# A change to a kernel

A Trainium2 kernel in raw Bass for eight cores. Each change is traced through the code before it is run; then its result is given, and at the end why.

## The inputs

From the reference program:

~~~python
kernel_name = 'mk_early_fusion_embed_d1_tok_img768_r4_5ec75c'
~~~

The reference program's inputs, by name, type and shape, before any split over the cores:

~~~text
x: float32 [32, 3, 96, 96]
x_txt: int32 [32, 128]
mask_BS_i1_0: int32 [32, 128]
L0_tok_gamma: float32 [3840]
L0_tok_beta: float32 [3840]
L0_tok_W: float32 [3840, 192]
L0_tok_b: float32 [192]
L0_txt_emb_word: float32 [8000, 192]
L0_txt_emb_pos: float32 [1024, 192]
L0_txt_emb_ln_s: float32 [192]
L0_txt_emb_ln_b: float32 [192]
L0_txt_Wq: float32 [4, 192, 192]
L0_txt_bq: float32 [4, 192]
L0_txt_Wk: float32 [4, 192, 192]
L0_txt_bk: float32 [4, 192]
L0_txt_Wv: float32 [4, 192, 192]
L0_txt_bv: float32 [4, 192]
L0_txt_Wo: float32 [4, 192, 192]
L0_txt_bo: float32 [4, 192]
L0_txt_ln1_s: float32 [4, 192]
L0_txt_ln1_b: float32 [4, 192]
L0_txt_W1: float32 [4, 192, 768]
L0_txt_b1: float32 [4, 768]
L0_txt_W2: float32 [4, 768, 192]
L0_txt_b2: float32 [4, 192]
L0_txt_ln2_s: float32 [4, 192]
L0_txt_ln2_b: float32 [4, 192]
L0_attn_Wi: float32 [192, 384]
L0_attn_bi: float32 [384]
L0_attn_Wconv: float32 [192, 4]
L0_attn_bconv: float32 [192]
L0_attn_Wdt: float32 [192, 192]
L0_attn_bdt: float32 [192]
L0_attn_WB: float32 [192, 3072]
L0_attn_bB: float32 [3072]
L0_attn_WC: float32 [192, 3072]
L0_attn_bC: float32 [3072]
L0_attn_A_log: float32 [192, 16]
L0_attn_D: float32 [192]
L0_attn_Wo: float32 [192, 192]
L0_attn_bo: float32 [192]
L0_ffn_slot_params: float32 [192, 8, 4]
L0_ffn_scale: float32 []
L0_ffn_W_down: float32 [8, 192, 24]
L0_ffn_b_down: float32 [8, 24]
L0_ffn_W_up: float32 [8, 24, 192]
L0_ffn_b_up: float32 [8, 192]
~~~

## The kernel

This version passes the check below. Parts that the changes do not touch are left out, as marked.

~~~python
from contextlib import ExitStack
import numpy as np
import concourse.bass as bass
from concourse import mybir
ALU = mybir.AluOpType
ACT = mybir.ActivationFunctionType
AX = mybir.AxisListType
F32 = mybir.dt.float32
BF16 = mybir.dt.bfloat16
F16 = mybir.dt.float16
I32 = mybir.dt.int32
P = 128
# ... lines 13 to 17 left out
S = 128
# ... lines 19 to 21 left out
NH = 12
DH = D // NH
# ... lines 24 to 29 left out
MASKED = -2.0 ** 50
# ... lines 31 to 34 left out
Q_SCALE = DH ** -0.5 / W_SCALE
SLOTS = 32
# ... lines 37 to 40 left out
ROW_GROUP = (1, 3, 0, 2)
# ... lines 42 to 134 left out
class SsmWeights:
# ... lines 136 to 144 left out
    def stage_buffers(self, sb):
        self.stage = sb("stage", [P, self.N_BUF, 3, self.COLUMNS])
        self.high = sb("high", [P, self.N_BUF, self.COLUMNS], F16)
    def piece(self, i):
        name, w = (("wB", self.wB), ("wC", self.wC))[i // (self.N_PIECES // 2)]
        c = i % (self.N_PIECES // 2) * self.COLUMNS
        return name, w, slice(c, c + self.COLUMNS)
    def load(self, sp, i):
        name, _, at = self.piece(i)
        w, st = self.io[name][:, at], self.stage[:, i % self.N_BUF]
# ... lines 155 to 161 left out
    def make_high(self, act, i):
        _, w, at = self.piece(i)
        self.wait_loaded(act, i)
        self.nc.scalar.mul(w[:, 0, at], self.stage[:, i % self.N_BUF, 0], W_SCALE)
        self.nc.scalar.mul(w[:, 2, at], self.stage[:, i % self.N_BUF, 1], W_SCALE)
        self.nc.scalar.mul(self.high[:, i % self.N_BUF], self.stage[:, i % self.N_BUF, 2], self.low_scale[:, 0:1]).then_inc(self.high_done, 1)
    def make_low(self, dve, i, part):
        _, w, at = self.piece(i)
        dve.wait_ge(self.high_done, i + 1)
        st, vector = self.stage[:, i % self.N_BUF], self.nc.vector
        if part == 0:
            vector.scalar_tensor_tensor(w[:, 1, at], st[:, 0], W_SCALE, w[:, 0, at], ALU.mult, ALU.subtract)
        else:
            vector.scalar_tensor_tensor(w[:, 3, at], st[:, 2], W_SCALE, self.high[:, i % self.N_BUF], ALU.mult, ALU.subtract).then_inc(self.low_done, 1)
def text_encoder(nc, io, sem, H, consts, weights, ssm_weights, small, key_bias, f_h, image_placed):
    ident, ident_bf, half, q_scale = (consts[k] for k in ("ident", "ident_bf", "half", "q_scale"))
    with ExitStack() as ctx:
# ... lines 179 to 182 left out
        xT16 = sb("xT16", [P, 2, 4, S], F16)
        v_sb = sb("v_sb", [P, 2, NH // 2, 3 * DH])
        ones_v = sb("ones_v", [P, 3 * DH])
        oT0, oT1 = sb("oT0", [P, S]), sb("oT1", [D1 + 1, S])
        log_den = sb("log_den", [P, 2, S])
        r_den0, r_den1 = sb("r_den0", [P, S]), sb("r_den1", [D1, S])
        xres = sb("xres", [P, 2, D])
        stats = sb("stats", [P, 6])
        mv = sb("mv", [P, 2, 2])
        rstd = sb("rstd", [P, 2])
        var_eps = sb("var_eps", [P, 2])
        h_b2 = sb("h_b2", [P, B, D])
        score = psum("txt_scores", [P, 4, 512])
        bank = [score[:, i] for i in range(4)] + [psum(f"txt_bank{i}", [P, 512]) for i in range(4, 8)]
        q16, q_masked = sb("q16", [P, 2, 3, S], F16), sb("q_masked", [P, 3, S], F16)
        q_valid = sb("q_valid", [P, 2, 3, S], F16)
        k16 = sb("k16", [P, 2, 2, 3, S], F16)
        neg_max = sb("neg_max", [P, 4, 3])
        shift = sb("shift", [P, 4, 3, S], BF16)
        probsT = sb("probsT", [P, 4, 3, S])
        fT, fT16 = sb("fT", [P, 2, NF * S]), sb("fT16", [P, 2, 2, NF * S], F16)
        row_max, no_key = sb("row_max", [P, B]), sb("no_key", [P, B], BF16)
        valid = sb("valid", [P, B, S], F16)
        pad_row, ones_row = sb("pad_row", [1, B, S], BF16), sb("ones_row", [1, P], BF16)
        s_const = sem("txt_constants_set")
        s_nk, s_nkp, s_valid = sem("no_key_steps"), sem("no_key_spread"), sem("valid_done")
        s_xT, s_xh, s_xl = sem("xT_done"), sem("xT_high"), sem("xT_low")
        s_sc, s_max, s_shift, s_scT, s_exp = sem("scores_done"), sem("max_done"), sem("shift_done"), sem("scoresT_done"), sem("exp_done")
        s_q, s_kv = sem("q_done"), sem("kv_done")
        s_kh, s_qh = sem("k_high"), sem("q_high")
        s_qe, s_ke, s_qv = sem("q_copied"), sem("k_copied"), sem("q_valid_done")
        s_pv, s_rd, s_rl, s_oTe = sem("pv_done"), sem("reciprocal_steps"), sem("last_reciprocal"), sem("oT_done")
        s_wo, s_xadd, s_st, s_stat = sem("wo_done"), sem("attn_added"), sem("attn_bn"), sem("attn_stats")
        s_h, s_pc, s_hb = sem("attn_h_written"), sem("attn_pool_steps"), sem("h_with_b2")
        s_ag, f_ag = sem("attn_aggr"), sem("ffn_aggr")
        f_1, f_g, f_2 = sem("ffn1_done"), sem("gelu_done"), sem("ffn2_done")
        f_c, f_st, f_stat = sem("ffn_added"), sem("ffn_bn"), sem("ffn_stats")
        f_pc = sem("ffn_pool_steps")
        f_fh, f_fl = sem("gelu_high"), sem("gelu_low")
        GELU_HALVES = ((0, 512), (512, NF * S))
        LAST = B - 1
        def attn_nth(g):
            return 2 * B * (g // B) + g % B
        def ffn_nth(w):
            return 2 * B * (w // B) + B + w % B
        def ffn1_banks(w):
            first, second = ((5, 0), (1, 2), (3, 4), (1, 2))[w % B]
            return bank[first][:, 0:512], bank[second][:, 0:256]
        def ffn2_out(w):
            return bank[0 if w % B == 1 else 6][:, 0:D]
        with nc.Block() as block:
            @block.sync
            def _(sp):
                def load_attn(l):
                    sp.wait_ge(weights.attn_low_done, l)
                    weights.load_attn(sp, l)
                def load_ffn(l):
                    sp.wait_ge(weights.ffn_low_done, l)
                    weights.load_ffn(sp, l)
                def load_rows(l):
                    sp.wait_ge(s_h, B * (l - 1) + 1)
                    weights.load_attn_rows(sp, l)
                    sp.wait_ge(f_h, B * l + 1)
# ... lines 246 to 252 stand in the diff
                for l in range(1, L):
                    if l + 1 < L:
                        load_attn(l + 1)
                    ssm_weights.load(sp, 2 * l)
                    load_rows(l)
                    if l + 1 < L:
                        load_ffn(l + 1)
                    ssm_weights.load(sp, 2 * l + 1)
                small.wait_late(sp)
                sp.wait_ge(image_placed, 16 * B)
            @block.tensor
            def _(pe):
                def x_transposed(n, u, added):
                    if n:
                        pe.wait_ge(s_xl, n)
                    if added:
                        pe.wait_ge(s_xadd, added)
                    nc.tensor.transpose(bank[7][:, 0:S], H[:, u, 0:P], ident[:])
                    nc.tensor.transpose(bank[7][0:D1, S:2 * S], H[:, u, P:D], ident[:]).then_inc(s_xT, 1)
                def attn_x_transposed(g):
                    l, u = divmod(g, B)
                    pe.wait_ge(f_h, g + 1 if l else B)
                    x_transposed(attn_nth(g), u, l * B)
                def ffn_x_transposed(w):
                    l, u = divmod(w, B)
                    pe.wait_ge(s_h, w + 1)
                    x_transposed(ffn_nth(w), u, l * B + (2, 3, 3, 4)[u])
                def project_q(g):
                    l, u = divmod(g, B)
                    par = g % 2
                    w_qkv = weights.qkv[:, l % 2]
                    pe.wait_ge(s_xl, attn_nth(g) + 1)
                    if g:
                        pe.wait_ge(s_qe, g)
                    if g and u == 0:
                        pe.wait_ge(f_g, 2 * (g - 2) + 2)
                    for t in range(3):
                        for k, (a, b, rows) in enumerate(PASSES):
                            nc.tensor.matmul(bank[4][:, t * S:(t + 1) * S], w_qkv[0:rows, a, t * P:(t + 1) * P], xT16[0:rows, par, b, :],
                                             start=(k == 0), stop=(k == len(PASSES) - 1))
                    for k, (a, b, rows) in enumerate(PASSES):
                        last = nc.tensor.matmul(bank[4][:, 3 * S:3 * S + D1], xT16[0:rows, par, b, :], w_qkv[0:rows, a, 7 * P:QKV],
                                                start=(k == 0), stop=(k == len(PASSES) - 1))
                    last.then_inc(s_q, 1)
                def project_kv(g):
                    l, u = divmod(g, B)
                    par = g % 2
                    w_qkv = weights.qkv[:, l % 2]
                    pe.wait_ge(s_xl, attn_nth(g) + 1)
                    pe.wait_ge(weights.attn_low_done, l + 1)
                    if g:
                        pe.wait_ge(s_ke, g)
                    if g and u == 0:
                        pe.wait_ge(f_g, 2 * (g - B) + 1)
                    for t in (3, 4, 5):
                        for k, (a, b, rows) in enumerate(PASSES):
                            nc.tensor.matmul(bank[5][:, (t - 3) * S:(t - 2) * S], w_qkv[0:rows, a, t * P:(t + 1) * P], xT16[0:rows, par, b, :],
                                             start=(k == 0), stop=(k == len(PASSES) - 1))
                    for k, (a, b, rows) in enumerate(PASSES):
                        last = nc.tensor.matmul(bank[5][:, 3 * S:4 * S], xT16[0:rows, par, b, :], w_qkv[0:rows, a, 6 * P:7 * P],
                                                start=(k == 0), stop=(k == len(PASSES) - 1))
                    last.then_inc(s_kv, 1)
                def scores(g):
# ... lines 316 to 326 left out
                    for r0 in (0, 2):
                        for i in range(3):
                            for r in (r0, r0 + 1):
                                at = slice(32 * ROW_GROUP[r], 32 * ROW_GROUP[r] + 32)
                                last = nc.tensor.matmul(bank[r][:, i * S:(i + 1) * S], q16[at, g % 2, i, :], k16[at, g % 2, 0, i, :],
                                                        start=False, stop=True, skip_group_check=True)
                        last.then_inc(s_sc, 1)
                def scores_by_key(g, r0):
# ... lines 335 to 341 left out
                    for i in range(3):
                        for part in range(2):
                            for r in (r0, r0 + 1):
                                at = slice(32 * ROW_GROUP[r], 32 * ROW_GROUP[r] + 32)
                                last = nc.tensor.matmul(bank[r][:, i * S:(i + 1) * S], k16[at, g % 2, part, i, :], q_valid[at, g % 2, i, :],
                                                        start=False, stop=(part == 1), skip_group_check=True)
                    last.then_inc(s_scT, 1)
                def outputs(g):
# ... lines 350 to 356 left out
                    nc.tensor.matmul(bank[6][:, 2 * S:4 * S].rearrange("p (t s) -> p t s", t=2), ones_row[:],
                                     pad_row[:, u:u + 1].to_broadcast([1, 2, S]), start=True, stop=True)
                    for den, tile in ((0, 0), (1, 0), (None, 1)):
                        for odd in range(2):
                            for c in range(4):
                                pair = c if tile == 0 else 4 + c % 2
                                sums = den if tile == 0 else c // 2
                                h = 2 * pair + odd
                                r = next(r for r in range(4) if h in HEADS_OF_GROUP[r])
                                i = HEADS_OF_GROUP[r].index(h)
                                at = slice(DH * odd, DH * odd + 2 * DH)
                                out = bank[6][32 * c:32 * (c + 1), (2 * sums + tile) * S:(2 * sums + tile + 1) * S]
                                last = nc.tensor.matmul(out, ones_v[:, at] if sums else v_sb[:, g % 2, pair, at], probsT[:, r, i, :],
                                                        start=False, stop=(odd == 1), skip_group_check=True)
                    last.then_inc(s_pv, 1)
                def project_o(g):
                    l, u = divmod(g, B)
                    pe.wait_ge(s_oTe, g + 1)
                    pe.wait_ge(s_xl, attn_nth(l * B + LAST) + (1, 1, 2, 4)[u])
                    if g:
                        pe.wait_ge(s_xadd, g)
                    if u == 0:
                        weights.wait_attn_rows(pe, l)
                    nc.tensor.matmul(bank[7][:, 256:256 + D], oT0[:], weights.wo0[:, l % 2], start=True, stop=False)
                    nc.tensor.matmul(bank[7][:, 256:256 + D], oT1[:], weights.wo1[:, l % 2], start=False, stop=True).then_inc(s_wo, 1)
                def ffn1(w, chunks=(0, NF)):
                    l, u = divmod(w, B)
                    w1 = weights.w1[:, l % 2]
                    pe.wait_ge(s_xl, ffn_nth(w) + 1)
                    if u == 0 and chunks[0] == 0:
                        pe.wait_ge(weights.ffn_low_done, l + 1)
                        pe.wait_ge(s_ke, B * (l + 1))
                    elif u < 2:
                        pe.wait_ge(s_exp, 2 * B * (l + 1))
                    elif u == 2:
                        pe.wait_ge(s_exp, 2 * B * (l + 1))
                        pe.wait_ge(s_qe, B * (l + 1))
                    else:
                        pe.wait_ge(f_g, 2 * (w - 2) + 2)
                    for c in range(*chunks):
                        out = ffn1_banks(w)[c // 4][:, (c % 4) * S:(c % 4 + 1) * S]
                        for k, (a, b, rows) in enumerate(PASSES):
                            last = nc.tensor.matmul(out, w1[0:rows, a, c * P:(c + 1) * P], xT16[0:rows, w % 2, b, :],
                                                    start=(k == 0), stop=(k == len(PASSES) - 1))
                        if c in (3, NF - 1):
                            last.then_inc(f_1, 1)
                def ffn2(w):
                    l, u = divmod(w, B)
                    w2 = weights.w2[:, l % 2]
                    if u == 0:
                        pe.wait_ge(s_oTe, B * (l + 1))
                    elif u == 1:
                        pe.wait_ge(f_g, 2 * w)
                    else:
                        pe.wait_ge(f_c, w - (u == 2))
                    for c in range(NF):
                        if c in (0, 4):
                            pe.wait_ge(f_fl, 2 * w + 1 + c // 4)
                        for a, b in ((0, 0), (0, 1), (1, 0)):
                            last = nc.tensor.matmul(ffn2_out(w), fT16[:, w % 2, a, c * S:(c + 1) * S], w2[:, b, c, :],
                                                    start=(c + a + b == 0), stop=(c == NF - 1 and a == 1))
                    last.then_inc(f_2, 1)
                def rows_without_keys():
                    for u in range(B):
                        pe.wait_ge(s_nk, 2)
# ... lines 422 to 429 stand in the diff
                pe.wait_ge(s_valid, 1)
                scores(0)
                project_kv(1)
                for l in range(L):
                    g = l * B
                    project_q(g + 1)
                    if l:
                        ffn2(g - 1)
                    attn_x_transposed(g + 2)
                    scores_by_key(g, 0)
                    scores_by_key(g, 2)
                    for u in range(B - 1):
                        scores(g + u + 1)
                        outputs(g + u)
                        if u + 2 < B:
                            project_kv(g + u + 2)
                        else:
                            ffn_x_transposed(g)
                        scores_by_key(g + u + 1, 0)
                        if u + 3 < B:
                            attn_x_transposed(g + u + 3)
                        if u + 2 < B:
                            project_q(g + u + 2)
                        else:
                            ffn1(g, (0, 4))
                        scores_by_key(g + u + 1, 2)
                        project_o(g + u)
                    ffn_x_transposed(g + 1)
                    outputs(g + LAST)
                    ffn1(g, (4, NF))
                    ffn1(g + 1)
                    ffn_x_transposed(g + 2)
                    project_o(g + LAST)
                    ffn1(g + 2)
                    ffn2(g)
                    ffn_x_transposed(g + 3)
                    ffn2(g + 1)
                    ffn1(g + 3)
                    if l + 1 < L:
                        attn_x_transposed(g + B)
                    ffn2(g + 2)
                    if l + 1 < L:
                        project_kv(g + B)
                        attn_x_transposed(g + B + 1)
                        project_q(g + B)
                        project_kv(g + B + 1)
                        scores(g + B)
                    else:
                        ffn2(g + 3)
            @block.scalar
            def _(act):
                def wait_last_reader(n):
                    l, u = divmod(n, 2 * B)
                    if u < B:
                        act.wait_ge(s_q, l * B + u + 1)
                        act.wait_ge(s_kv, l * B + u + 1)
                    else:
                        act.wait_ge(f_1, 2 * (l * B + u - B) + 2)
                def x_high(n):
                    act.wait_ge(s_xT, n + 1)
                    if n >= 2:
                        wait_last_reader(n - 2)
                    nc.scalar.copy(xT16[:, n % 2, 0, :], bank[7][:, 0:S])
                    nc.scalar.copy(xT16[0:D1, n % 2, 2:4, :],
                                   bank[7][0:D1, S:2 * S].unsqueeze(1).to_broadcast([D1, 2, S])).then_inc(s_xh, 1)
                def copy_v(g, b, pairs):
                    n = pairs.stop - pairs.start
                    return nc.scalar.mul(v_sb[:, g % 2, pairs, :].rearrange("p n (b e) -> p n b e", e=DH)[:, :, 0:3:2, :],
                                         b[:, 3 * S:3 * S + 2 * DH * n].rearrange("p (n b e) -> p n b e", b=2, e=DH), 1.0 / W_SCALE)
                def high_kv(g):
                    act.wait_ge(s_kv, g + 1)
                    if g >= 2:
                        act.wait_ge(s_scT, 2 * (g - 1))
                        act.wait_ge(s_pv, g - 1)
                    nc.scalar.mul(k16[:, g % 2, 0].rearrange("p t s -> p (t s)"), bank[5][:, 0:3 * S], 1.0 / W_SCALE)
                    copy_v(g, bank[5], slice(0, 4)).then_inc(s_kh, 1)
                def high_qv(g):
                    act.wait_ge(s_q, g + 1)
                    if g:
                        act.wait_ge(s_qe, g)
                    nc.scalar.mul(q_masked[:].rearrange("p t s -> p (t s)"), bank[4][:, 0:3 * S], q_scale[:, 0:1])
                    copy_v(g, bank[4], slice(4, 6)).then_inc(s_qh, 1)
                def probabilities(g, r0):
                    act.wait_ge(s_scT, 2 * g + r0 // 2 + 1)
                    if g:
                        act.wait_ge(s_pv, g)
                    nc.scalar.activation(probsT[:, r0:r0 + 2].rearrange("p r i s -> p r (i s)"), score[:, r0:r0 + 2, 0:3 * S],
                                         ACT.Exp).then_inc(s_exp, 1)
                def denominators(g):
                    n = 2 * ((B - 1) * (g // B) + g % B)
                    act.wait_ge(s_pv, g + 1)
                    if g:
                        act.wait_ge(s_oTe, g)
                    nc.scalar.activation(log_den[:, 0], bank[6][:, 2 * S:3 * S], ACT.Ln)
                    nc.scalar.activation(log_den[D1:P, 1], bank[6][D1:P, 3 * S:4 * S], ACT.Ln).then_inc(s_rd, 1)
                    act.wait_ge(s_rd, n + 1)
                    nc.scalar.activation(r_den0[:], log_den[:, 0], ACT.Exp, scale=-1.0)
                    nc.scalar.activation(r_den1[:], log_den[D1:P, 1], ACT.Exp, scale=-1.0).then_inc(s_rd, 1)
                def gelu(w):
                    if w >= 2:
                        act.wait_ge(f_2, w - 1)
                    for k, (lo, hi) in enumerate(GELU_HALVES):
                        act.wait_ge(f_1, 2 * w + k + 1)
                        nc.scalar.activation(fT[:, w % 2, lo:hi], ffn1_banks(w)[k], ACT.Gelu, scale=1.0 / W_SCALE).then_inc(f_g, 1)
                        act.wait_ge(f_g, 2 * w + k + 1)
# ... lines 535 to 540 stand in the diff
                high_kv(1)
                for l in range(L):
                    g = l * B
                    high_qv(g + 1)
                    x_high(attn_nth(g + 2))
                    probabilities(g, 0)
                    probabilities(g, 2)
                    if l:
                        weights.ffn_high(act, l, 1)
                    if l == 1:
                        small.setup_act(act)
                    for u in range(B - 1):
                        denominators(g + u)
                        if u + 2 < B:
                            high_kv(g + u + 2)
                        else:
                            x_high(ffn_nth(g))
                        probabilities(g + u + 1, 0)
                        if u + 3 < B:
                            x_high(attn_nth(g + u + 3))
                        if u + 2 < B:
                            high_qv(g + u + 2)
                        probabilities(g + u + 1, 2)
                        if u == 0 and l + 1 < L:
                            weights.attn_high(act, l + 1)
                        if u == 1:
                            ssm_weights.make_high(act, 2 * l)
                    load_table(nc, GELU_SET)
                    x_high(ffn_nth(g + 1))
                    gelu(g)
                    x_high(ffn_nth(g + 2))
                    gelu(g + 1)
                    if l + 1 < L:
                        weights.ffn_high(act, l + 1, 0)
                    x_high(ffn_nth(g + 3))
                    gelu(g + 2)
                    ssm_weights.make_high(act, 2 * l + 1)
                    if l + 1 < L:
                        x_high(attn_nth(g + B))
                    gelu(g + 3)
                    if l + 1 < L:
                        load_table(nc, EXP_AND_LN)
                        high_kv(g + B)
                        x_high(attn_nth(g + B + 1))
                        high_qv(g + B)
                        high_kv(g + B + 1)
            @block.vector
            def _(dve):
                def x_low(n):
                    dve.wait_ge(s_xh, n + 1)
                    nc.vector.tensor_tensor(xT16[:, n % 2, 1, :], bank[7][:, 0:S], xT16[:, n % 2, 0, :], ALU.subtract)
                    nc.vector.tensor_tensor(xT16[D1:P, n % 2, 2, :], bank[7][0:D1, S:2 * S], xT16[0:D1, n % 2, 3, :],
                                            ALU.subtract).then_inc(s_xl, 1)
                def low_k(g):
                    dve.wait_ge(s_kh, g + 1)
                    nc.vector.scalar_tensor_tensor(k16[:, g % 2, 1].rearrange("p t s -> p (t s)"), bank[5][:, 0:3 * S], 1.0 / W_SCALE,
                                                   k16[:, g % 2, 0].rearrange("p t s -> p (t s)"), ALU.mult, ALU.subtract).then_inc(s_ke, 1)
                def halves_q(g):
# ... lines 599 to 618 left out
                    nc.vector.bn_aggr(mv[:, par, :], stats[:]).then_inc(aggregated, 1)
                    dve.wait_ge(aggregated, g + 1)
                    nc.vector.tensor_scalar(var_eps[:, par:par + 1], mv[:, par, 1:2], EPS_TXT, None, ALU.add).then_inc(ready, 1)
                    nc.vector.scalar_tensor_tensor(xres[:, par, :], xres[:, par, :], mv[:, par, 0:1], scale,
                                                   ALU.subtract, ALU.mult).then_inc(stepped, 1)
                def residual_stats(g):
                    l = g // B
                    if g % B == 0:
                        weights.wait_attn_rows(dve, l)
                    dve.wait_ge(s_xadd, g + 1)
                    centred(g % 2, g, s_st, s_ag, s_stat, weights.ln1_s[:, l % 2])
                def attention_norm(g):
                    l, u = divmod(g, B)
                    dve.wait_ge(s_st, 2 * g + 2)
                    dve.wait_ge(s_pc, g + 1)
                    nc.vector.scalar_tensor_tensor(H[:, u, :], xres[:, g % 2, :], rstd[:, g % 2:g % 2 + 1], weights.ln1_b[:, l % 2],
                                                   ALU.mult, ALU.add).then_inc(s_h, 1)
                def ffn_norm(w):
                    l, u = divmod(w, B)
                    dve.wait_ge(f_st, 2 * w + 2)
                    dve.wait_ge(f_pc, w + 1)
                    dve.wait_ge(s_hb, w + 1)
                    nc.vector.scalar_tensor_tensor(H[:, u, :], xres[:, w % 2, :], rstd[:, w % 2:w % 2 + 1], weights.ln2_b[:, l % 2],
                                                   ALU.mult, ALU.add).then_inc(f_h, 1)
                def negative_max(g, r0):
                    dve.wait_ge(s_sc, 2 * g + r0 // 2 + 1)
                    if g:
                        dve.wait_ge(s_shift, 4 * (g - 1) + r0 + 2)
                    nc.vector.tensor_reduce(neg_max[:, r0:r0 + 2, :], score[:, r0:r0 + 2, 0:3 * S].rearrange("p r (i s) -> p r i s", i=3),
                                            AX.X, ALU.max, negate=True).then_inc(s_max, 1)
                def reciprocal(g):
                    dve.wait_ge(s_pv, g + 1)
                    nc.vector.reciprocal(r_den0[:], bank[6][:, 2 * S:3 * S])
                    nc.vector.reciprocal(r_den1[:], bank[6][D1:P, 3 * S:4 * S]).then_inc(s_rl, 1)
                def normalise(g):
                    l, u = divmod(g, B)
                    if u < LAST:
                        dve.wait_ge(s_rd, 2 * (LAST * l + u) + 2)
                    else:
                        dve.wait_ge(s_rl, l + 1)
                    if g:
                        dve.wait_ge(s_wo, g)
                    nc.vector.tensor_tensor(oT0[:], bank[6][:, 0:S], r_den0[:], ALU.mult)
                    nc.vector.tensor_tensor(oT1[0:D1], bank[6][0:D1, S:2 * S], r_den1[:], ALU.mult).then_inc(s_oTe, 1)
                def gelu_low(w):
                    for k, (lo, hi) in enumerate(GELU_HALVES):
                        dve.wait_ge(f_fh, 2 * w + k + 1)
                        nc.vector.tensor_tensor(fT16[:, w % 2, 1, lo:hi], fT[:, w % 2, lo:hi], fT16[:, w % 2, 0, lo:hi], ALU.subtract).then_inc(f_fl, 1)
                def ffn_residual(w):
                    l, u = divmod(w, B)
                    par = w % 2
                    dve.wait_ge(f_2, w + 1)
                    dve.wait_ge(s_hb, w + 1)
                    if u >= 2:
                        dve.wait_ge(f_h, B + w - 1)
                    else:
                        dve.wait_ge(s_h, w + 3)
                    nc.vector.scalar_tensor_tensor(xres[:, par, :], ffn2_out(w), 1.0 / W_SCALE, h_b2[:, u, :], ALU.mult, ALU.add).then_inc(f_c, 1)
# ... lines 677 to 697 stand in the diff
                for part in range(3):
                    weights.ffn_low(dve, 0, part)
                low_k(1)
                negative_max(0, 0)
                negative_max(0, 2)
                for l in range(L):
                    g = l * B
                    halves_q(g + 1)
                    if l:
                        ffn_residual(g - 1)
                    x_low(attn_nth(g + 2))
                    if l:
                        ffn_norm(g - 1)
                    if l == 1:
                        small.setup_dve(dve)
                    for u in range(B - 1):
                        if u:
                            residual(g + u - 1)
                        negative_max(g + u + 1, 0)
                        negative_max(g + u + 1, 2)
                        if u:
                            residual_stats(g + u - 1)
                        normalise(g + u)
                        if u + 2 < B:
                            low_k(g + u + 2)
                        else:
                            x_low(ffn_nth(g))
                        if u:
                            attention_norm(g + u - 1)
                        if u == 0 and l:
                            weights.ffn_low(dve, l, 0)
                        if u == 1 and l:
                            weights.ffn_low(dve, l, 2)
                        if u + 3 < B:
                            x_low(attn_nth(g + u + 3))
                        if u + 2 < B:
                            halves_q(g + u + 2)
                        if u == 0 and l:
                            weights.ffn_low(dve, l, 1)
                        if u == 1 and l:
                            ssm_weights.make_low(dve, 2 * l - 1, 0)
                        if u == 2 and l:
                            ssm_weights.make_low(dve, 2 * l - 1, 1)
                        if u == 2 and l + 1 < L:
                            weights.attn_low(dve, l + 1, 0)
                    residual(g + LAST - 1)
                    residual_stats(g + LAST - 1)
                    x_low(ffn_nth(g + 1))
                    if l + 1 < L:
                        weights.attn_low(dve, l + 1, 1)
                    attention_norm(g + LAST - 1)
                    reciprocal(g + LAST)
                    normalise(g + LAST)
                    weights.wait_ffn_rows(dve, l)
                    gelu_low(g)
                    x_low(ffn_nth(g + 2))
                    residual(g + LAST)
                    residual_stats(g + LAST)
                    gelu_low(g + 1)
                    attention_norm(g + LAST)
                    if l == 1:
                        small.setup_slots(dve)
                    ffn_residual(g)
                    x_low(ffn_nth(g + 3))
                    ffn_norm(g)
                    ssm_weights.make_low(dve, 2 * l, 0)
                    ffn_residual(g + 1)
                    gelu_low(g + 2)
                    ffn_norm(g + 1)
                    ssm_weights.make_low(dve, 2 * l, 1)
                    if l + 1 < L:
                        x_low(attn_nth(g + B))
                    else:
                        gelu_low(g + 3)
                    ffn_residual(g + 2)
                    if l + 1 < L:
                        low_k(g + B)
                        x_low(attn_nth(g + B + 1))
                    ffn_norm(g + 2)
                    if l + 1 < L:
                        halves_q(g + B)
                        gelu_low(g + 3)
                        low_k(g + B + 1)
                        negative_max(g + B, 0)
                        negative_max(g + B, 2)
                    else:
                        ffn_residual(g + 3)
                        for part in range(2):
                            ssm_weights.make_low(dve, 2 * l + 1, part)
                        ffn_norm(g + 3)
            @block.gpsimd
            def _(pool):
                def attention_rstd(g):
                    par = g % 2
                    pool.wait_ge(s_stat, g + 1)
                    if g % B >= 2:
                        pool.wait_ge(s_h, g - 1)
                    elif g >= B:
                        pool.wait_ge(f_h, B + g - 1)
                    nc.gpsimd.tensor_tensor(rstd[:, par:par + 1], var_eps[:, par:par + 1], half[:], ALU.pow).then_inc(s_pc, 1)
                def ffn_rstd(w):
                    par = w % 2
                    pool.wait_ge(f_stat, w + 1)
                    if w % B >= 2:
                        pool.wait_ge(f_h, B + w - 1)
                    else:
                        pool.wait_ge(s_h, w + 3)
                    nc.gpsimd.tensor_tensor(rstd[:, par:par + 1], var_eps[:, par:par + 1], half[:], ALU.pow).then_inc(f_pc, 1)
                def h_plus_b2(w):
                    l, u = divmod(w, B)
                    if u == 0:
                        weights.wait_ffn_rows(pool, l)
                    pool.wait_ge(s_h, w + 1)
                    nc.gpsimd.tensor_tensor(h_b2[:, u, :], H[:, u, :], weights.b2_rows[:, l % 2], ALU.add).then_inc(s_hb, 1)
                def shifts(g, r0):
                    pool.wait_ge(s_max, 2 * g + r0 // 2 + 1)
                    if g:
                        pool.wait_ge(s_scT, 2 * (g - 1) + r0 // 2 + 1)
# ... lines 816 to 821 stand in the diff
                    shifts(g, 2)
                    if l:
                        ffn_rstd(g - 1)
                    if l == 1:
                        small.setup_pool(pool)
                    for u in range(B - 1):
                        shifts(g + u + 1, 0)
                        shifts(g + u + 1, 2)
                        if u:
                            attention_rstd(g + u - 1)
                        if u:
                            h_plus_b2(g + u - 1)
                    attention_rstd(g + LAST - 1)
                    h_plus_b2(g + LAST - 1)
                    attention_rstd(g + LAST)
                    h_plus_b2(g + LAST)
                    for u in range(B - 1):
                        ffn_rstd(g + u)
                    if l + 1 == L:
                        ffn_rstd(g + LAST)
def text_layout(x):
    def with_bias(w, b):
        return np.concatenate([w, b[:, None, :]], axis=1)
    wq = with_bias(x["L0_txt_Wq"], x["L0_txt_bq"])
    wk = with_bias(x["L0_txt_Wk"], x["L0_txt_bk"])
    wv = with_bias(x["L0_txt_Wv"], x["L0_txt_bv"])
    wq_tiles = np.zeros((L, D + 1, 3 * P), np.float32)
    wk_tiles = np.zeros((L, D + 1, 3 * P), np.float32)
    for r in range(4):
        for i, h in enumerate(HEADS_OF_GROUP[r]):
            for a in (i * P + 32 * ROW_GROUP[r], i * P + 32 * ROW_GROUP[r] + DH):
                wq_tiles[:, :, a:a + DH] = wq[:, :, DH * h:DH * h + DH]
                wk_tiles[:, :, a:a + DH] = wk[:, :, DH * h:DH * h + DH]
    wo = with_bias(x["L0_txt_Wo"], x["L0_txt_bo"])
    return dict(
        q_scale=np.where(np.arange(P) % 32 < DH, 0.0, Q_SCALE).astype(np.float32)[:, None],
        emb=x["L0_txt_emb_word"], pos=x["L0_txt_emb_pos"][:S],
        emb_ln_s=x["L0_txt_emb_ln_s"], emb_ln_b=x["L0_txt_emb_ln_b"],
        wqkv=np.concatenate([wq_tiles, wk_tiles, wv], axis=2), wo=wo,
        w1=with_bias(x["L0_txt_W1"], x["L0_txt_b1"]), w2=x["L0_txt_W2"], b2=x["L0_txt_b2"],
        ln1_s=x["L0_txt_ln1_s"], ln1_b=x["L0_txt_ln1_b"], ln2_s=x["L0_txt_ln2_s"], ln2_b=x["L0_txt_ln2_b"],
    )
PD = 16 * 16 * 15
WF = 3 * 18 * 18
CH = 108
NCH = WF // CH
N_TILES = 2
TOK_ROWS = B * N_IMG // N_TILES
def patch_embedding(nc, io, sem, H, H_img, consts, weights, small, key_bias, f_h, s_back):
    ident, half, band, q_scale = consts["ident"], consts["half"], consts["band"], consts["q_scale"]
    R = TOK_ROWS
    with ExitStack() as ctx:
        def sb(name, shape, dt=F32):
            return ctx.enter_context(nc.sbuf_tensor(name, shape, dt, side="right"))
        xw = sb("tok_x", [R, N_TILES, WF])
        w5 = sb("tok_w5", [CH, 5, NCH, D])
        g5 = sb("tok_g5", [CH, 5, NCH])
        b5 = sb("tok_b5", [CH, 5, NCH])
# ... lines 880 to 899 left out
        s_gw, s_const = sem("tok_w_steps"), sem("tok_const_ready")
# ... lines 901 to 917 left out
        with nc.Block() as block:
# ... lines 919 to 947 left out
            def _(dve):
# ... lines 949 to 994 left out
                nc.vector.tensor_scalar(key_bias[:].rearrange("p b s -> p (b s)"), mask_i[:], 0.0, MASKED,
                                        ALU.is_le, ALU.mult).then_inc(s_kb, 1)
# ... lines 997 to 1021 left out
                nc.vector.tensor_copy(const_rows[:], tb[5][:, 0:D]).then_inc(s_const, 1)
                dve.wait_ge(s_const, 1)
# ... lines 1024 to 1105 left out
def core_layout(x, core):
    mine = slice(core * B, (core + 1) * B)
# ... lines 1108 to 1186 left out
def ssm_and_slots(nc, io, sem, H, H_img, consts, ssm_weights, small):
    wB, wC = ssm_weights.wB, ssm_weights.wC
# ... lines 1189 to 1191 left out
    with ExitStack() as ctx:
# ... lines 1193 to 1197 left out
        with ExitStack() as tmp:
# ... lines 1199 to 1237 left out
            with nc.Block() as block:
                @block.tensor
                def _(pe):
                    def one_tile(tile, bank, w0, w1, c0, x0, x1, done):
                        at = slice(c0 + tile * P, c0 + (tile + 1) * P)
                        nc.tensor.matmul(bank[:, 0:W2T], w0[:, at], x0, start=True, stop=False)
                        last = nc.tensor.matmul(bank[:, 0:W2T], w1[:, at], x1, start=False, stop=True)
# ... lines 1245 to 1319 left out
                    def scan_steps(j, first, last_pair):
# ... lines 1321 to 1324 left out
                        for n in range(UNITS):
# ... lines 1326 to 1330 left out
                            if m == UNITS // 2:
                                pe.wait_ge(ssm_weights.low_done, ssm_weights.N_PIECES)
# ... lines 1333 to 1672 left out
def slot_experts(nc, io, sem, H, H_img, xt0, xt1, c_all, pb, small):
    with ExitStack() as ctx:
# ... lines 1675 to 1684 left out
        def block_of(e):
            row = EXPERT_ROWS * (e % EXPERTS_PER_CHUNK)
            return row, e // EXPERTS_PER_CHUNK, slice(NP_ * e, NP_ * (e + 1))
        with nc.Block() as block:
# ... lines 1689 to 1696 left out
            def _(pe):
# ... lines 1698 to 1708 left out
                for b in range(B):
                    at = slice(SLOTS * b, SLOTS * (b + 1))
                    nc.tensor.matmul(pb[b][:, D:2 * D], c_all[at, N_IMG:T], y_slots[at, :], start=True, stop=True)
                    nc.tensor.matmul(pb[4 + b][0:N_IMG, 0:D], c_all[at, 0:N_IMG], y_slots[at, :], start=True, stop=True).then_inc(o_mm, 1)
# ... lines 1713 to 1768 left out
def build(nc, io):
    with ExitStack() as ctx:
# ... lines 1771 to 1788 left out
        with ExitStack() as text_ctx:
# ... lines 1790 to 1793 left out
            ssm_weights = SsmWeights(nc, right_sb, sem, io, weights.low_scale)
            ssm_weights.stage_buffers(right_sb)
            text_encoder(nc, io, sem, H, consts, weights, ssm_weights, small, key_bias, f_h, image_placed)
        ssm_and_slots(nc, io, sem, H, H_img, consts, ssm_weights, small)
def kernel(**inputs):
# ... lines 1799 to 1802 left out
    shared = {**text_layout(x), **tok_layout(x), **ssm_layout(x),
              "ident": np.eye(P, dtype=np.float32), "band": np.where(far, MASKED, 0.0).astype(np.float32)}
# ... lines 1805 to 1808 left out
    for name, a in {**shared, **own[0]}.items():
        io[name] = nc.dram_tensor(f"in_{name}", a.shape, mybir.dt.from_np(a.dtype), kind="ExternalInput").ap()
    io["out"] = nc.dram_tensor("out_h", (B, T, D), F32, kind="ExternalOutput").ap()
# ... lines 1812 to 1815 left out
~~~

## The check

Each version is built for the chip and then run in the instruction-level simulator with its race detector on. The run must end, and the outputs must be finite and agree with the reference within bounds. A version can fail by a data race, a semaphore race, a deadlock, NaN or inf, wrong values, a read of memory that it has not written, or a refusal by the build. The simulator fills memory that was never written with NaN and refuses most reads of bytes that still belong to an earlier tile. The race detector takes semaphore waits and drains, with what follows from them, as order. Queue order serves between TensorE's matmuls and transposes, except in the row-tile case below; on another engine it does not order a compute instruction's write after an earlier compute instruction's read, whatever the distance. It also counts as data races, when nothing orders them, two engines on one PSUM bank and 32-partition quadrant, reads included; two matmuls from different row tiles of one tiling mode into one bank and quadrant; and two Pool instructions in which different Q7 cores both read or both write the same 16 partitions, the cores being counted from each operand's start partition. A wait on an engine's compute instruction covers its earlier compute instructions. Most reads of SBUF or PSUM bytes last written under another tensor's name are refused, padding included.

## Change 1, to the kernel above

~~~diff
--- before.py
+++ after.py
@@ -246,7 +246,7 @@
                     weights.load_ffn_rows(sp, l)
                 load_attn(1)
                 load_ffn(1)
-                sp.wait_ge(s_const, 2)
+                sp.wait_ge(s_const, 3)
                 ssm_weights.load(sp, 0)
                 ssm_weights.load(sp, 1)
                 small.load_late(sp)
@@ -422,8 +422,8 @@
                         last = nc.tensor.matmul(bank[0][:, u * S:(u + 1) * S], no_key[:, u:u + 1].to_broadcast([P, P]), ident_bf[:],
                                                 start=True, stop=True)
                     last.then_inc(s_nkp, 1)
+                attn_x_transposed(0)
                 rows_without_keys()
-                attn_x_transposed(0)
                 project_kv(0)
                 project_q(0)
                 attn_x_transposed(1)
@@ -535,6 +535,7 @@
                         nc.scalar.copy(fT16[:, w % 2, 0, lo:hi], fT[:, w % 2, lo:hi]).then_inc(f_fh, 1)
                 act.wait_ge(s_const, 1)
                 x_high(0)
+                act.wait_ge(s_const, 2)
                 high_kv(0)
                 high_qv(0)
                 x_high(1)
@@ -677,21 +678,15 @@
                     dve.wait_ge(f_c, w + 1)
                     centred(par, w, f_st, f_ag, f_stat, weights.ln2_s[:, l % 2])
                 nc.vector.tensor_reduce(row_max[:], key_bias[:], AX.X, ALU.max).then_inc(s_nk, 1)
-                nc.vector.memset(xT16[:, :, 3], 1.0)
+                dve.wait_ge(s_nk, 1)
+                nc.vector.tensor_scalar(no_key[:], row_max[:], 0.5 * MASKED, None, ALU.is_le).then_inc(s_nk, 1)
                 nc.vector.memset(oT1[:], 1.0)
                 nc.vector.memset(ones_row[:], 1.0)
-                nc.vector.memset(v_sb[:], 0.0)
-                nc.vector.memset(ones_v[:], 1.0).then_inc(s_const, 1)
-                dve.wait_ge(s_nk, 1)
-                nc.vector.tensor_scalar(no_key[:], row_max[:], 0.5 * MASKED, None, ALU.is_le).then_inc(s_nk, 1)
-                nc.vector.memset(ssm_weights.stage[:, :, 2], 0.0).then_inc(s_const, 1)
-                dve.wait_ge(s_const, 2)
-                nc.vector.memset(ones_v[:, DH:2 * DH], 0.0)
+                x_low(0)
                 dve.wait_ge(s_nkp, 1)
                 no_keys = bank[0][:].rearrange("p (b s) -> p b s", b=B)
                 nc.vector.tensor_scalar(valid[:], no_keys, -1.0, 1.0, ALU.mult, ALU.add)
                 nc.vector.tensor_scalar(pad_row[:], no_keys[0:1], float(N_PAD), None, ALU.mult).then_inc(s_valid, 1)
-                x_low(0)
                 low_k(0)
                 halves_q(0)
                 x_low(1)
@@ -816,6 +811,12 @@
                     for r in (r0, r0 + 1):
                         nc.gpsimd.tensor_tensor(shift[:, r], key_bias[:, g % B:g % B + 1, :].to_broadcast([P, 3, S]),
                                                 neg_max[:, r].unsqueeze(2).to_broadcast([P, 3, S]), ALU.add).then_inc(s_shift, 1)
+                nc.gpsimd.memset(xT16[:, :, 3], 1.0).then_inc(s_const, 1)
+                nc.gpsimd.memset(v_sb[:], 0.0)
+                for at, value in ((slice(0, DH), 1.0), (slice(DH, 2 * DH), 0.0), (slice(2 * DH, 3 * DH), 1.0)):
+                    last = nc.gpsimd.memset(ones_v[:, at], value)
+                last.then_inc(s_const, 1)
+                nc.gpsimd.memset(ssm_weights.stage[:, :, 2], 0.0).then_inc(s_const, 1)
                 for l in range(L):
                     g = l * B
                     shifts(g, 0)
~~~

### Trace

1. Hunks in order.
 - SP: `sp.wait_ge(s_const, 3)` replaces 2, ahead of the `ssm_weights.load` pieces.
 - PE: `attn_x_transposed(0)` (H, ident, bank 7, `s_xT`) moves ahead of `rows_without_keys()` (bank 0, `s_nk`, `s_nkp`).
 - ACT: new `act.wait_ge(s_const, 2)` between `x_high(0)` and `high_kv(0)`.
 - DVE prologue: memsets of xT16, v_sb, ones_v and stage leave, with two `s_const` increments and the wait for 2. `no_key` moves up. `x_low(0)` moves before the `s_nkp` wait.
 - Pool: memsets of `xT16[:, :, 3]` (s_const to 1), v_sb, three slices of ones_v (s_const to 2) and `stage[:, :, 2]` (s_const to 3).

2. Count of `s_const`. Pool issues three increments, each on a memset. No printed increment by another engine remains in this function. The waits are ACT 1, ACT 2 and SP 3, so every value is reached. Can a wait be met by the wrong increment? All three come from one queue. The Trainium skill (GPSIMD Engine Reference) says each core goes through its share in turn and an instruction completes when all eight cores are done, so a later memset cannot complete before an earlier one. Value 1 therefore means xT16, value 2 means v_sb and ones_v, and value 3 means stage. The v_sb memset carries no increment, but it stands before the ones_v memsets, and a wait on an engine's compute instruction covers its earlier compute instructions.

3. Legality of the Pool operands. All are SBUF tensors starting at partition 0 over 128 partitions, in fp16 or fp32. Memset is a Pool operation, and no PSUM is touched. The slices of ones_v with DH = 16 are 0:16, 16:32 and 32:48. They are disjoint, with values 1, 0, 1. The old pair (all ones, then zeros in DH:2*DH) left the same contents. Each Q7 core touches only its own partitions, since every start is partition 0; no two cores write the same 16 partitions.

4. xT16 slot 3. Pool writes all partitions of both parities. ACT then writes `xT16[0:D1, n % 2, 2:4, :]` with D1 = 64. Is the overlap ordered? `act.wait_ge(s_const, 1)` stands before `x_high(0)`, and all later x_high calls follow it. DVE's `x_low(0)` writes slots 1 and 2 and reads slots 0 and 3, after `s_xh` 1, which follows that ACT wait. PE reads rows of slot 3, the bias ones among them, after `s_xl` 1. The chain Pool, ACT, DVE, PE holds for both parities, because one memset covers both.

5. v_sb. The first other writer is `copy_v(0, ...)` in `high_kv(0)`, now behind `act.wait_ge(s_const, 2)`. The next is `high_qv(0)`, later on ACT. The middle zero columns are never rewritten. The reader is `outputs`, on PE. Its own waits are partly left out, but `project_kv(1)` precedes it and waits `s_ke` 1. DVE gives that in `low_k(0)` after `s_kh` 1, which ACT gives after passing s_const 2. So PE knows of the memsets of v_sb and ones_v before `outputs(0)`.

6. Stage. `ssm_weights.load(sp, 0)` follows s_const 3, so each DMA into the stage comes after the Pool memset. `make_high` waits for the load, and `make_low` waits for `high_done`. Both reads of `stage[..., 2]` are behind Pool's memset through SP and the DMA. Which part of slot 2 the load fills is left out; the change does not alter it.

7. Could the order of PE and DVE lock up? PE: f_h ≥ B, transposes, s_xT = 1, then s_nk ≥ 2. DVE: reduce gives s_nk 1, wait 1, no_key gives 2, two memsets, then `x_low(0)` waits s_xh 1. ACT: s_const 1 from Pool, which waits on nothing there; s_xT 1; s_xh 1. DVE proceeds to s_xl 1 and waits s_nkp 1, which PE gives after s_nk 2, with no dependence on x_low. PE then passes `project_kv(0)` on s_xl 1. `low_k(0)` waits s_kh, which needs s_kv 1 and s_const 2. PE reaches `s_valid` 1 before `scores(0)`; DVE gives it before low_k(0). No cycle appears.

8. no_key and row_max. The read of row_max stands behind `dve.wait_ge(s_nk, 1)`; the matmuls wait for 2. Both hold. The increments to s_nk are separated by that wait.

9. PSUM. `x_low(0)` reads bank 7 while PE writes bank 0. ACT's reads of bank 7 are finished by s_xh. While DVE reads bank 0 for `valid`, PE works on banks 5 and 4. `attn_x_transposed(1)` overwrites bank 7 only after s_xl 1, which covers DVE's read and, through s_xh, ACT's. `scores(0)` reuses bank 0 after s_valid 1, which follows both reads of bank 0. No two engines meet on a bank.

10. Same-engine data on DVE. `valid` is read in `halves_q(0)`, whose lines are left out. Formerly `x_low(0)` lay between; now pad_row and `low_k(0)` do. The Trainium skill (VectorE: DVE Perf Modes) reports stale reads between consecutive operations, removed by a semaphore or one intervening DVE op. At least two still intervene. The removed x_low gave no wait tied to s_valid, since its s_xh does not depend on that value.

11. oT1 and ones_row stay on DVE before the s_valid increment. PE waits s_valid 1 before `scores(0)`, hence before `outputs(0)` and `project_o(0)`. The order for their readers holds.

12. Start of the block. Pool now writes at once, and stage lies on the side that tok_x used earlier. PE's first write is now bank 7, behind f_h ≥ B rather than s_nk 2. Is the previous phase finished? The embedding runs in its own `nc.Block()`. Whether the end of that block orders all engines is not printed, and the Trainium skill does not say. DVE's first memsets in the earlier version also had no printed wait on other engines' last reads of that space, but that alone does not cover Pool. This stays a residual risk, with no printed line showing an unordered access.

13. Weighing. Counts, chains and banks all close on printed lines. The riskiest new access is Pool's memset of v_sb, written later by ACT; `act.wait_ge(s_const, 2)` before `high_kv(0)` closes it. The unseen block boundary would give a data race if it fails, the only likely alternative. The forecast is a pass.

Verdict before the run: it passes the check (chance of passing: 83 in 100).

### Result

The version passed the check. It also gave the right result on a Trainium2 chip.

## Why change 1 passed

A near version read memory that it had not written, or went out of bounds:

~~~text
RuntimeError: Attempt to read data for sbuf tensor xT16 (id: 86) accessed memory that's partially uninitialized
~~~

From that version to this one:

~~~diff
--- before.py
+++ after.py
@@ -247,5 +247,5 @@
                 load_attn(1)
                 load_ffn(1)
-                sp.wait_ge(s_const, 2)
+                sp.wait_ge(s_const, 3)
                 ssm_weights.load(sp, 0)
                 ssm_weights.load(sp, 1)
@@ -423,6 +423,6 @@
                                                 start=True, stop=True)
                     last.then_inc(s_nkp, 1)
+                attn_x_transposed(0)
                 rows_without_keys()
-                attn_x_transposed(0)
                 project_kv(0)
                 project_q(0)
@@ -536,4 +536,5 @@
                 act.wait_ge(s_const, 1)
                 x_high(0)
+                act.wait_ge(s_const, 2)
                 high_kv(0)
                 high_qv(0)
@@ -681,5 +682,5 @@
                 nc.vector.tensor_scalar(no_key[:], row_max[:], 0.5 * MASKED, None, ALU.is_le).then_inc(s_nk, 1)
                 nc.vector.memset(oT1[:], 1.0)
-                nc.vector.memset(ones_row[:], 1.0).then_inc(s_const, 1)
+                nc.vector.memset(ones_row[:], 1.0)
                 x_low(0)
                 dve.wait_ge(s_nkp, 1)
@@ -811,4 +812,10 @@
                         nc.gpsimd.tensor_tensor(shift[:, r], key_bias[:, g % B:g % B + 1, :].to_broadcast([P, 3, S]),
                                                 neg_max[:, r].unsqueeze(2).to_broadcast([P, 3, S]), ALU.add).then_inc(s_shift, 1)
+                nc.gpsimd.memset(xT16[:, :, 3], 1.0).then_inc(s_const, 1)
+                nc.gpsimd.memset(v_sb[:], 0.0)
+                for at, value in ((slice(0, DH), 1.0), (slice(DH, 2 * DH), 0.0), (slice(2 * DH, 3 * DH), 1.0)):
+                    last = nc.gpsimd.memset(ones_v[:, at], value)
+                last.then_inc(s_const, 1)
+                nc.gpsimd.memset(ssm_weights.stage[:, :, 2], 0.0).then_inc(s_const, 1)
                 for l in range(L):
                     g = l * B
~~~

The place most easily broken was `xT16[:, :, 3]`. `x_high` writes only partitions `0:D1` of slot 3, so partition `D1` and those above it are not reached, so the constant rows for the bias come from a memset alone. Now `nc.gpsimd.memset(xT16[:, :, 3], 1.0).then_inc(s_const, 1)` supplies them. ACT's `act.wait_ge(s_const, 1)` before `x_high(0)` orders its overlapping writes, and `s_xh` then `s_xl` carry the order to DVE and to `project_kv(0)`.

The near version lacks every Pool memset, and no printed line there writes the rest of slot 3. Its `s_const` reached 1 from `memset(ones_row[:], 1.0)`, so ACT went on and xT16 was only partly filled: "partially uninitialized". The message names xT16 but not the reader; likely it is a `project_kv(0)` matmul over `xT16[0:rows, par, b, :]`, whose `PASSES` is left out.

For v_sb and ones_v the added `act.wait_ge(s_const, 2)` before `high_kv(0)` does the same. The three increments stand on one Pool queue. The rule that deciding bytes must be written before a read comes from the stated check; the order comes from the code's semaphore chain. The chip run also gave the right result.

The trace in hindsight. The forecast was right. Step 4 decided it: the memset covers both parities and the chain from Pool to PE is printed.

Step 9 says "PE works on banks 5 and 4" while DVE reads bank 0. `attn_x_transposed(1)` stands before `pe.wait_ge(s_valid, 1)`, so bank 7 can be written in that window too. It is harmless, since bank 7 is waited for through `s_xl` 1.

Step 6 rested on the left-out lines of `load`, step 10 on those of `halves_q`, and step 12 on a block boundary that is not printed. The pass shows that the simulator found no fault at any of the three, and the chip run gave right values. It does not state the rule at the boundary.

To carry over. When initial memsets move to another engine, check that each constant row which no later write fills still has its writer, and that the first overlapping writer is ordered after that memset by a semaphore wait or a drain, or by what follows from them: for example by a semaphore value raised by that very memset or by a later compute instruction of the same engine.
